# A change to a kernel

A Trainium2 kernel in raw Bass. Each change is traced through the code before it is run; then its result is given, and at the end why.

## The inputs

From the reference program:

~~~python
kernel_name = 'mk_adaln_ffn_d2_seqx_r4_87d449'
~~~

The reference program's inputs, by name, type and shape:

~~~text
x: float32 [64, 64, 1024]
cond_128: float32 [64, 128]
fside_S_0: float32 [64]
L0_cond_weight: float32 [64, 16, 9]
L0_cond_c_weight: float32 [64, 128]
L0_ffn_weight: float32 [1024, 1024]
L1_cond_W0: float32 [128, 128]
L1_cond_b0: float32 [128]
L1_cond_W1: float32 [128, 128]
L1_cond_b1: float32 [128]
L1_cond_W2: float32 [128, 8]
L1_cond_b2: float32 [8]
L1_cond_weight: float32 [8, 64, 64, 1]
L1_cond_bias_k: float32 [8, 64]
L1_ffn_W: float32 [1024, 1024]
L1_ffn_b: float32 [1024]
L1_ffn_A: float32 [1024, 32]
L1_ffn_Bmat: float32 [32, 1024]
L1_ffn_LiMEs: float32 [8, 32]
~~~

## The kernel

This version passes the check below. Parts that the changes do not touch are left out, as marked.

~~~python
from contextlib import ExitStack
import numpy as np
import concourse.bass as bass
from concourse import mybir
F32 = mybir.dt.float32
F16 = mybir.dt.float16
BF16 = mybir.dt.bfloat16
U32 = mybir.dt.uint32
I32 = mybir.dt.int32
ALU = mybir.AluOpType
ACT = mybir.ActivationFunctionType
AX = mybir.AxisListType
P = 128
# ... lines 14 to 19 left out
NT = B // 2
# ... lines 21 to 35 left out
RING = 6
ORD = 4
KEPT = NT - ORD
SAVED = NT - RING
ORDER = tuple(range(KEPT, NT)) + tuple(range(SAVED, KEPT)) + tuple(range(SAVED))
# ... lines 41 to 43 left out
W_ABS, W_BOUND, W_SUMS, W_SPLIT, W_TURN = 3, 12, 13, 14, 27
# ... lines 45 to 56 left out
def program(nc, x, x_phases, conv_taps, pack, w_nat, w_rows, w_q, mix_w, mix_rows, w_b, b_ffn, out):
    ctx = ExitStack()
    with ctx:
        ctx.enter_context(nc.allow_non_contiguous_dma(reason="small weights"))
        def sb(name, shape, dt):
            return ctx.enter_context(nc.sbuf_tensor(name, shape, dt))
        sems = {}
        def sem(name):
            if name not in sems:
                sems[name] = ctx.enter_context(nc.semaphore(name))
            return sems[name]
        def wait(eng, name, val):
            if val > 0:
                eng.wait_ge(sem(name), val)
# ... lines 71 to 84 left out
        x_in = sb("x_in", [P, 3, L], F32)
        x_ph = sb("x_ph", [P, 3, PHW], F32)
        x_split = sb("x_split", [P, 2, 2, PHW], F16)
        split_flat = x_split[:, :, :, :].rearrange("p s a n -> p (s a n)").bitcast(F32)
        x_part = split_flat[:, 0:2 * L].rearrange("p (a n) -> p a n", a=2)
        yb = sb("yb", [P, 2, 8, MB], F32)
        yv = sb("yv", [P, 8, MB], F32)
        yq_both = sb("yq_both", [P, 2, L], BF16)
        yq = yv[:, :, :].bitcast(F16).rearrange("p s (m w) -> p s m w", w=2)[:, :, :, 0]
        yqT = yq_both[:, :, :].rearrange("p a (s m) -> p a s m", s=PH)
        f_all = sb("f_all", [P, 2 * L + 8], F16)
        f_both = f_all[:, 0:2 * L].rearrange("p (a l) -> p a l", a=2)
        f16 = f_both[:, 0, :]
        abs_junk = f_all[:, L:2 * L].bitcast(BF16)
        phase_junk = f_all[:, L:2 * L + 8].bitcast(BF16)
        x1 = sb("x1", [P, 2, L], F32)
        wst = sb("wst", [P, 2, L], F32)
        wsc_b = sb("wsc_b", [P, L], F32)
        bias_b = sb("bias_b", [P, E], F32)
        x_more = sb("x_more", [P, 2, L], F32)
        row_bias = sb("row_bias", [P, L], F32)
        b_rank = row_bias[0:R, :]
        att_sets = x_more[:, 0, 0:8 * NT].rearrange("p (t s) -> p t s", s=8)
        ident = sb("ident", [P, P], F32)
# ... lines 109 to 114 stand in the diff
        pk = sb("pk", [P, PACK_W], F32)
        b_flat = sb("b_flat", [P, 256], F32)
        kw_flat = sb("kw_flat", [P, 256], F32)
        bias_flat = sb("bias_flat", [P, NL], F32)
        ybias = sb("ybias", [P, NT, GRP, 2], F32)
        agg_b = sb("agg_b", [B, CH], F32)
        mixb_row = sb("mixb_row", [NT, P], F32)
        row_ends = sb("row_ends", [NT, 3, P], F16)
        w_ends = sb("w_ends", [NL, 2, P], F16)
        b_ends = sb("b_ends", [P, 2, NL], F16)
        h0 = sb("h0", [HID, B], F32)
        h1 = sb("h1", [HID, B], F32)
        att = sb("att", [B, NK], F32)
        att_e = sb("att_e", [B, NK], F32)
        att_s = sb("att_s", [B, 4], F32)
        att_n = sb("att_n", [B, NK], F32)
        att_rep = sb("att_rep", [B, 8, NK, 2], F32)
        attT = sb("attT", [NK, B], F32)
        pair_of = sb("pair_of", [B, NT], F32)
        half_of = sb("half_of", [B, 2], F32)
        set_mask = sb("set_mask", [P, 8], F32)
        set_mask_s = sb("set_mask_s", [P, 8], F32)
        wq_max = sb("wq_max", [P, NL], F32)
        wq_scale = sb("wq_scale", [P, NL], F32)
# ... lines 139 to 147 left out
        s_exp = sb("s_exp", [P, 7], F32)
        s_up = sb("s_up", [P, 7], F32)
        s_down = sb("s_down", [P, 7], F32)
        w_sum = sb("w_sum", [P, NL], F32)
        w_max = sb("w_max", [P, 1], F32)
        w_top = sb("w_top", [1, 1], F32)
        w_exp = sb("w_exp", [P, 1], F32)
        w_up = sb("w_up", [P, 1], F32)
        w_down = sb("w_down", [P, 1], F32)
        rowmax = sb("rowmax", [P, 8], F32)
        chanmax = sb("chanmax", [8, CG], F32)
        chanmax_rep = sb("chanmax_rep", [P, PH, CG], F32)
        yscale = sb("yscale", [P, 8], F32)
        yinv = sb("yinv", [P, 8], F32)
        tok_junk = sb("tok_junk", [P, 8], F32)
        tok_scale = sb("tok_scale", [P, NT], F32)
        x_sum = sb("x_sum", [P, NT], F32)
        x_bound = sb("x_bound", [P, 2], F32)
        x_up = sb("x_up", [P, NT], F32)
        x_down = sb("x_down", [P, NT], F32)
        t_sum = sb("t_sum", [P, NT], F32)
        bound = sb("bound", [P, 2, NT], F32)
        t_up = sb("t_up", [P, NT], F32)
# ... lines 171 to 176 stand in the diff
        z_max = sb("z_max", [R, NT], F32)
        z_top = sb("z_top", [NT, 1], F32)
        z_col4 = sb("z_col4", [NT, 4], F32)
        z_both = sb("z_both", [P, 2, NT], F32)
        unscale_d, z_up = z_both[:, 0, :], z_both[:, 1, :]
        z_unit = sb("z_unit", [P, 2], F32)
        row_floor = sb("row_floor", [P, 2], F32)
        pair_down = sb("pair_down", [P, KEPT], F32)
        pair_top = sb("pair_top", [P, PAIRS], F32)
        pair_inv = sb("pair_inv", [P, KEPT], F32)
        gsm = sb("gsm", [P, 6, NJ], F32)
        gmx = sb("gmx", [P, 8], F32)
        g_top = sb("g_top", [2, 1], F32)
        gate = yb[:, 0, :, :].rearrange("p n (j e) -> p n j e", e=E)
        top8 = yv[:, 0, :].rearrange("p (j e) -> p j e", e=E)
        gateT = wsc_b[:, 0:P]
        ps = ctx.enter_context(nc.psum_tensor("ps", [P, 8 * 512], F32))
        def bank(n, k=1):
            return ps[:, n * 512:(n + k) * 512]
        ps_conv, ps_mix, ps_tr, ps_small, ps_dense = bank(0, 2), bank(2, 2), bank(4), bank(5), bank(6, 2)
        ps_trh = ps_tr.bitcast(F16)
        ps_g = bank(2, 4)
        ends_dram = nc.dram_tensor("ends_scratch", [3, NT, P], F16, kind="Internal").ap()
# ... lines 200 to 202 left out
        x2_dram = nc.dram_tensor("x2_scratch", [SAVED, P, L], F32, kind="Internal").ap()
# ... lines 204 to 261 left out
        def _(sp):
# ... lines 263 to 299 left out
            sp.dma_start(bias_b[:, :], b_ffn[0:E].rearrange("(a l) -> a l", a=1).to_broadcast([P, E])).then_inc(sem("b_loaded"), 16)
# ... lines 301 to 303 left out
            sp.dma_start(zT[64:ZW, :], aggb_dram.rearrange("(a n) -> a n", a=1).to_broadcast([ZR, NTOK])).then_inc(sem("agg_b_loaded"), 16)
# ... lines 305 to 308 left out
            def save_x2(t):
                wait(sp, "hi_ready", 2 * t + 2)
                sp.dma_start(x2_dram[t], ring[:, t % RING, :]).then_inc(sem(f"x2_moved{t % RING}"), 16)
# ... lines 312 to 342 left out
                    sp.wait_ge(sem("x1_ready"), 2 * NT)
                elif n < 6:
                    sp.wait_ge(sem("mix_ready"), 2 * NT)
                    sp.wait_ge(sem("x1sum_ready"), SPLIT)
                    sp.wait_ge(sem(f"x1_saved{n % 2}"), 16 * (NT // 2))
                elif n < NXB:
                    sp.wait_ge(sem("t_lo_ready"), 6)
                else:
                    sp.wait_ge(sem(f"xb_moved{n % NXB}"), 32 * (n // NXB))
                sp.wait_ge(sem(f"x1_saved{t % 2}"), 16 * (t // 2 + 1))
                sp.dma_start(xb(n), x1_dram[t]).then_inc(sem(f"xb_moved{n % NXB}"), 16)
            def fetch_x2(n):
                t = ORDER[n]
                if n < RING + ORD:
                    sp.wait_ge(sem("dense_ready"), 2 * (n - RING) + 2)
                else:
                    sp.wait_ge(sem("s_lo_ready"), 2 * ((n - RING - ORD) // 2 + 1))
                sp.wait_ge(sem(f"x2_moved{t % RING}"), 16 * (t // RING + 1))
                sp.dma_start(ring[:, x2_slot(n), :], x2_dram[t]).then_inc(sem(f"x2_moved{x2_slot(n)}"), 16)
            for c in range(1, NT + 3):
                if c == 3:
                    for t in range(5, SPLIT):
                        load_phases(t)
                if c >= 3 and c + LEAD + 1 < NT:
# ... lines 367 to 372 stand in the diff
                    load_x(c)
                if 0 <= c + 1 - W_ABS < NL:
                    load_w(c + 1 - W_ABS)
                if c + 2 in split_steps:
# ... lines 377 to 384 stand in the diff
                    load_t(1)
                if c == T_SCALE + 1:
                    load_t(2)
                if c == NT:
                    fetch_x1(0)
            sp.wait_ge(sem("row_parts_ready"), 2)
            sp.dma_start(rows_dram[0:2].rearrange("a (k n) -> k a n", n=P), w_ends[:, :, :]).then_inc(sem("scratch_saved"), 16)
            sp.dma_start(rows_dram[2:4].rearrange("a (p n) -> p a n", n=NL), b_ends[:, :, :]).then_inc(sem("scratch_saved"), 16)
            sp.wait_ge(sem("scratch_saved"), 48)
            for row, i in ((0, 0), (1, 1), (2, 0), (3, 2), (4, 3)):
                sp.dma_start(b_parts[3 * R + row:3 * R + row + 1, :], rows_dram[i:i + 1]).then_inc(sem("b_rows_loaded"), 16)
            for n in range(1, 6):
                fetch_x1(n)
            load_t(3)
            fetch_x2(6)
            fetch_x2(7)
            fetch_x1(6)
            fetch_x1(7)
            fetch_x2(8)
            fetch_x2(9)
            sp.wait_ge(sem("row_ends_ready"), 3)
            for i in range(3):
                sp.dma_start(ends_dram[i], row_ends[:, i, :]).then_inc(sem("scratch_saved"), 16)
# ... lines 408 to 417 left out
        def _(pe):
            mm, tr = nc.tensor.matmul, nc.tensor.transpose
            def wq_transposed(o):
# ... lines 421 to 425 left out
                for e in range(PH):
                    last = tr(bank(6 + o % 2).bitcast(F16)[:, e * P:(e + 1) * P], q[:, e, :, 0], identh[:, :])
                last.then_inc(sem("wqT_psum"), 1)
            def wq_scales_out(h):
# ... lines 430 to 434 left out
                for o in range(4 * h, 4 * h + 4):
                    last = mm(ps_mix[:, o * P:(o + 1) * P], wq_scale[:, o:o + 1].to_broadcast([P, P]), ident[:, :], start=True, stop=True)
                last.then_inc(sem("wsc_psum"), 1)
            def agg_weights(j):
# ... lines 439 to 442 left out
                for n in range(4 * j, 4 * j + 4):
                    o = n % 2 * 8 * NT
                    last = mm(agg_bank(n // 2)[:, o:o + 8 * NT], kw[:, n * P:(n + 1) * P], att_sets.rearrange("p t s -> p (t s)"), start=True, stop=True)
                last.then_inc(sem("agg_psum"), 1)
            def split_conv(t):
# ... lines 448 to 455 left out
                def part(i, g, o, k, w, view, first=False, last=False):
                    a, n = parts[i]
                    return mm(ps_conv[o, g * 2 * MB:(g + 1) * 2 * MB], conv_h[k, n, g, w.start + o.start:w.start + o.stop], xp[k, a, g, :, view],
# ... lines 459 to 472 left out
            def conv(t):
# ... lines 474 to 478 left out
                def part(g, o, k, w, view, first=False, last=False):
                    return mm(ps_conv[o, g * 2 * MB:(g + 1) * 2 * MB], conv_w[k, g, w.start + o.start:w.start + o.stop], xp[k, g, :, view],
# ... lines 481 to 494 left out
            def x_total(t):
                wait(pe, "xsum_ready", splits(t))
                wait(pe, "yinv_ready", t - LEAD)
                wait(pe, "x_scale_ready", 3 * splits(t - 1))
                top = x_sum[:, t:t + 1].bitcast(BF16)[:, 1:2]
                mm(ps_small[:, 140:141], ones_b[:, :], top, start=True, stop=True).then_inc(sem("x_total_psum"), 1)
            def batch_total(n):
                lo, hi = BATCHES[n]
                pe.wait_ge(sem("tile_sum_ready"), n + 1)
                wait(pe, "yinv_ready", hi)
                tops = t_sum[:, lo:hi].bitcast(BF16).rearrange("p (t w) -> p t w", w=2)[:, :, 1]
                mm(ps_small[:, 142:142 + hi - lo], ones_b[:, :], tops, start=True, stop=True).then_inc(sem("total_psum"), 1)
            def tokens_out(t):
# ... lines 508 to 511 left out
                for s in range(8):
                    o = 4 * (s % 2) + s // 2
                    last = tr(ps_trh[:, o * P:(o + 1) * P], yq[:, s, :], identh[:, :])
                last.then_inc(sem("yqT_psum"), 1)
            def mix(t):
# ... lines 517 to 523 left out
                for k in range(NL):
                    for j in range(2):
                        for e in range(2):
                            b, l = slice(e * CH, (e + 1) * CH), k * P + j * 64
                            last = mm(bank(2 + e)[j * 64:(j + 1) * 64, k * CH:(k + 1) * CH], x1[b, t % 2, l:l + 64], mixT[b, t, :],
                                      start=True, stop=True)
                last.then_inc(sem("mix_ready"), 2)
            def int_product(t, h, lo=0, hi=PH):
# ... lines 532 to 541 left out
                for p in range(lo, hi):
                    last = mm(acc_bank(t, h), yqT[:, t % 2, p, :], wqT[:, p, h * HALF:(h + 1) * HALF], start=p == 0, stop=p == PH - 1)
                if hi == PH:
                    last.then_inc(sem("acc_ready"), 1)
            def max_rows(t):
                wait(pe, "rowmax_ready", t + 1)
                wait(pe, "yinv_ready", t)
                wait(pe, "x_scale_ready", 3 * splits(min(t + LEAD, NT - 1)) - 2 if t >= 3 else 0)
                wait(pe, "bound_ready", len([hi for _, hi in BATCHES if hi <= t]))
                tr(ps_small[0:8, 0:P], rowmax[:, :], ident[:, :]).then_inc(sem("rowmaxT_ready"), 1)
            def max_back(t):
                wait(pe, "chanmax_ready", t + 1)
                tr(ps_small[:, 0:P], chanmax_rep[:, :, :].rearrange("p a c -> p (a c)"), ident[:, :]).then_inc(sem("max_psum"), 1)
            def z_bias_sums():
                pe.wait_ge(sem("z_w_ready"), 1)
                for n, c in ((0, 0), (1, 64)):
                    for k in range(NL):
                        last = mm(bank(7)[64:ZW, 0:1], z_w[:, k, c:c + ZR], ones16[:, 0:1],
                                  start=n == 0 and k == 0, stop=n == 1 and k == NL - 1)
                last.then_inc(sem("z_col_psum"), 1)
            def rank_pair(t):
# ... lines 563 to 574 left out
                if t < KEPT:
                    odd = x2_sums[:, s:s + 2, :, :].rearrange("p s c (a e) -> p s c a e", e=2)
                    def rows(k, group, first, end):
                        return mm(rank[group * R:group * R + R, 0:2 * P], z_f[:, k, 0:R], x2_sums[:, s:s + 2, k, :],
                                  start=first, stop=end, skip_group_check=True)
                    def experts(k, group, first, end):
                        o, cols = group * R, slice(0, P) if group == 3 else slice(2 * P, 3 * P)
                        return mm(rank[o:o + E, cols], z_f[:, k, R:ZR], odd[:, :, k, :, 1], start=first, stop=end, skip_group_check=True)
# ... lines 583 to 599 left out
                for k in range(NL):
                    mm(rank[0:ZW, 0:2 * P], z_w[:, k, :], x2_cols[:, s:s + 2, 0, k, :], start=k == 0, stop=False, skip_group_check=True)
                for k in range(NL):
                    o = 64 * (k % 2)
                    last = mm(rank[o:o + ZR, 0:2 * P], z_w[:, k, 0:ZR], x2_cols[:, s:s + 2, 1, k, :],
# ... lines 605 to 607 left out
            def logits_out(j):
# ... lines 609 to 613 left out
                return mm(ps_small[:, o:o + 2 * E], anchors[0:ZW, j, :, 1], gate_w[:, :], start=True, stop=True)
            def dense(n, h, lo=0, hi=NL):
# ... lines 616 to 627 left out
                for k in range(lo, hi):
                    for i, (a, w) in enumerate(((0, 0), (0, 1), (1, 0))):
                        last = mm(o, x2_cols[:, x2_slot(n), a, k, :], ffn_wT[:, w, k, h * HALF:(h + 1) * HALF],
# ... lines 631 to 633 left out
            def warm(n):
                for _ in range(n):
                    mm(bank(3), ones_b[:, :], ones_b[:, :].unsqueeze(1).to_broadcast([P, 4, P]), start=True, stop=True)
# ... lines 637 to 639 left out
            for g in range(GRP):
                last = mm(ps_small[:, 128 + g * B:128 + (g + 1) * B], pk[:, PACK["w_ctx"]][:, g * P:(g + 1) * P],
                          pk[:, PACK["condT"]], start=True, stop=True)
            last.then_inc(sem("ctx_psum"), 1)
            mm(bank(2)[:, 0:B], pk[:, PACK["mw0"]], pk[:, PACK["condT"]], start=True, stop=True).then_inc(sem("mlp_psum"), 1)
            warm(2)
            pe.wait_ge(sem("h_act"), 1)
            mm(bank(2)[:, 64:64 + B], pk[:, PACK["mw1"]], h0[:, :], start=True, stop=True).then_inc(sem("mlp_psum"), 1)
            warm(2)
            pe.wait_ge(sem("h_act"), 2)
            mm(bank(2)[0:B, 128:128 + NK], h1[:, :], pk[:, PACK["mw2"]], start=True, stop=True).then_inc(sem("mlp_psum"), 1)
# ... lines 651 to 653 left out
            mm(bank(3)[:, 0:NT], att_rep[:, :, :, :].rearrange("b s k e -> b (s k e)"), pair_of[:, :], start=True, stop=True).then_inc(sem("mlp_psum"), 1)
            tr(bank(2)[0:NK, 192:192 + B], att_n[:, :], ident[0:B, 0:B]).then_inc(sem("mlp_psum"), 1)
# ... lines 656 to 658 left out
            mm(bank(2)[0:B, 256:256 + CH], attT[:, :], pk[0:NK, PACK["mixb"]], start=True, stop=True).then_inc(sem("mlp_psum"), 1)
            tr(bank(2)[0:R, 384:384 + E], pk[0:E, PACK["limes"]], ident[0:E, 0:E]).then_inc(sem("mlp_psum"), 1)
# ... lines 661 to 678 left out
            int_product(0, 0)
            max_rows(2)
            int_product(0, 1)
            tokens_out(1)
            max_back(2)
            pe.wait_ge(sem("s_max_ready"), 9)
            tr(ps_small[0:9, 160:288], s_max[:, :], ident[:, :]).then_inc(sem("s_top_psum"), 1)
            conv(3)
            pe.wait_ge(sem("wqT_ready"), 7)
            int_product(1, 0, 0, 4)
            pe.wait_ge(sem("s_top_ready"), 1)
            pe.wait_ge(sem("yinv_ready"), 3)
            mm(ps_small[:, 300:309], s_top[:, 0:1].to_broadcast([9, P]), ident[0:9, 0:9], start=True, stop=True).then_inc(sem("s_top_psum"), 1)
            logits_at = {c: [] for c in range(W_BOUND + 2, NT)}
            j = 0
            for c in logits_at:
                while 2 * j + 2 <= z_done(c - 1) and len(logits_at[c]) < 2:
                    logits_at[c].append(j)
                    j += 1
            for c in range(3, NT):
                if 3 < c < SPLIT:
                    conv(c)
                elif c >= SPLIT:
# ... lines 702 to 711 stand in the diff
                    wait(pe, "yinv_ready", c)
                    for j in logits_at[c]:
                        logits_out(j)
                    int_product(c - 2, 0, 2, 4)
                elif c > 3:
                    int_product(c - 2, 0, 0, 4)
                else:
                    pe.wait_ge(sem("s_scale_ready"), 1)
# ... lines 720 to 725 stand in the diff
                    if c == BATCHES[n][1]:
# ... lines 727 to 732 stand in the diff
                int_product(c - 2, 1, 3, 8)
                max_back(c)
                tokens_out(c - 1)
                if c % 2 == 1 and c >= 5:
                    if c == W_TURN + 2:
                        pe.wait_ge(sem("row_parts_ready"), 1)
                    rank_pair(c - 5)
                if c == W_TURN:
                    pe.wait_ge(sem("w_sum_ready"), NL)
                    tr(rank_bank(0)[0:NL, 256:256 + P], w_sum[:, :], ident[:, :]).then_inc(sem("w_top_psum"), 1)
            dense(0, 0, 0, 4)
            batch_total(2)
            mix(NT - 3)
            dense(0, 0, 4, 8)
            int_product(NT - 2, 0)
            tokens_out(NT - 1)
            int_product(NT - 2, 1)
            dense(0, 1, 0, 5)
            mix(NT - 2)
            int_product(NT - 1, 0)
            int_product(NT - 1, 1)
            dense(0, 1, 5, 8)
            rank_pair(NT - 4)
# ... lines 756 to 763 left out
            logits_out(NJ - 2)
            logits_out(NJ - 1).then_inc(sem("logits_psum"), 1)
            dense(1, 1, 5, 8)
            dense(2, 0, 0, 3)
            pe.wait_ge(sem("gmax_ready"), 2)
            tr(ps_small[0:2, 0:P], gmx[:, 0:2], ident[:, :]).then_inc(sem("g_top_psum"), 1)
            dense(2, 0, 3, 6)
            pe.wait_ge(sem("gmax_ready"), 3)
            mm(ps_small[:, 128:130], g_top[:, 0:1].to_broadcast([2, P]), ident[0:2, 0:2], start=True, stop=True).then_inc(sem("g_top_psum"), 1)
            dense(2, 0, 6, 8)
            dense(2, 1)
            dense(3, 0)
            dense(3, 1, 0, 6)
            pe.wait_ge(sem("gate_ready"), 1)
            tr(ps_g[:, 0:P], gate[:, 7, :, :].rearrange("p j e -> p (j e)"), ident[:, :]).then_inc(sem("gateT_psum"), 1)
            dense(3, 1, 6, 8)
            pe.wait_ge(sem("gateT_ready"), 1)
            for i in range(4):
                for k in range(4):
                    q = slice(k * 32, (k + 1) * 32)
                    last = mm(bank(2 + k)[0:R, i * P:(i + 1) * P], limes_n[q, i, :], gateT[q, :], start=True, stop=True)
            last.then_inc(sem("pmix_psum"), 1)
            def z_max_out():
                pe.wait_ge(sem("z_max_ready"), 4)
# ... lines 788 to 796 stand in the diff
                if n == 0:
                    pe.wait_ge(sem("b_parts_ready"), 2)
                    pe.wait_ge(sem("b_rows_loaded"), 80)
                    pe.wait_ge(sem("z_rows_loaded"), 80)
                wait(pe, "delta_added", 2 * (n - 1))
                for h in range(2):
                    last = mm(delta_bank(n, h), z_parts[:, t * P:(t + 1) * P], b_parts[:, h * HALF:(h + 1) * HALF], start=True, stop=True)
                last.then_inc(sem("delta_ready"), 1)
            def x2_part(j, i, half):
                return lambda a, k: x_home(j, i)[:, a, (4 * half + k) * P:(4 * half + k + 1) * P]
            def s_part(j, i, s):
                return lambda a, k: s_home(j, i)[:, s, a, k * P:(k + 1) * P]
            def w_part_of(row, col):
                return lambda w, k: ffn_wT[:, w, 4 * row + k, col * HALF:(col + 1) * HALF]
            def t_part(r, col):
                return lambda w, k: t_home(k)[:, w, r, col * HALF:(col + 1) * HALF]
            def product(b, left, right, fresh, first=0, n=HALF):
                for k in range(4):
                    for i, (a, w) in enumerate(((0, 0), (0, 1), (1, 0))):
                        last = mm(b[:, 0:n], left(a, k), right(w, k)[:, first:first + n], start=fresh and k == 0 and i == 0, stop=k == 3 and i == 2, skip_group_check=True)
                last.then_inc(sem("prod_ready"), 1)
            def pair(j, deltas):
                sum_a, sum_b, sum_c = pair_banks(j)
                pe.wait_ge(sem("x_lo_ready"), 2 * j + 2)
# ... lines 821 to 870 left out
        def _(act):
# ... lines 872 to 913 left out
            def scale_rows(t):
                wait(act, "yinv_ready", t + 1)
# ... lines 916 to 947 left out
            def normalized(n):
                t, s = ORDER[n], x2_slot(n)
                act.wait_ge(sem(f"x2_moved{s}"), 16 * (len(range(s, SAVED, RING)) + n // RING))
# ... lines 951 to 1019 left out
            for c in range(3, NT):
# ... lines 1021 to 1027 left out
                if c == 3:
                    act.wait_ge(sem("zeros_ready"), 1)
                    A(zT[R:64, :].rearrange("p (a e) -> p a e", e=2)[:, :, 1], z_w[R:64, 0, 0:1].to_broadcast([64 - R, NTOK // 2]), ACT.Copy).then_inc(sem("zeros_ready"), 1)
# ... lines 1031 to 1118 left out
                    normalized(ORD + 2 * j + 4)
                    normalized(ORD + 2 * j + 5)
                    x_high(j + 2)
                for n in range(stored + due // 2, stored + due):
                    store(n)
                stored += due
                if j + 2 < PAIRS:
                    s_high(j + 2)
            store(NT - 2, slice(HALF, L), 4)
            store(NT - 1, slice(HALF, L), 5)
            store(NT - 2, slice(0, HALF), 7)
            store(NT - 1, slice(0, HALF // 2), 8)
            store(NT - 1, slice(HALF // 2, HALF), 9)
            for s in range(NXB):
                act.wait_ge(sem(f"xb_moved{s}"), 32 * len(range(s, NT, NXB)) + {(NT - 2) % NXB: 16, (NT - 1) % NXB: 32}.get(s, 0))
        @block.gpsimd
        def _(pool):
            g = nc.gpsimd
            g.memset(ones_b[:, :], 1.0).then_inc(sem("ones_ready"), 1)
            g.memset(ident[:, :], 0.0).then_inc(sem("ident_zero"), 1)
            g.memset(identb[:, :], 0.0).then_inc(sem("ident_zero"), 1)
            g.memset(identh[:, :], 0.0).then_inc(sem("ident_zero"), 1)
            pool.wait_ge(sem("ident_zero"), 3)
            for m in (ident, identb, identh):
# ... lines 1143 to 1148 stand in the diff
                s = wq_nat[:, o * L:(o + 1) * L]
                g.tensor_scalar(s, s, wq_inv[:, o:o + 1], MAGIC, ALU.mult, ALU.add).then_inc(sem("wq_rounded"), 1)
            for o in range(NL):
                wq_round(o)
            def add_layer0(t, h):
                wait(pool, "f_ready", 2 * t + h + 1)
                if h == 0:
                    wait(pool, f"x_loaded{t % 3}", 16 * (t // 3 + 1))
                    wait(pool, "mix_ready", 2 * t - 2)
                    wait(pool, "x1sum_ready", min(t - 1, SPLIT))
                    wait(pool, f"x1_saved{t % 2}", 16 * (t // 2))
                s = slice(h * HALF, (h + 1) * HALF)
                g.tensor_tensor(x1[:, t % 2, s], x_in[:, t % 3, s], f16[:, s], ALU.add).then_inc(sem("x1_ready"), 1)
            def phase_low(t):
                pool.wait_ge(sem("xh_ready"), splits(t))
                g.tensor_tensor(x_split[:, (t - SPLIT) % 2, 1, :], phases(t), x_split[:, (t - SPLIT) % 2, 0, :], ALU.subtract).then_inc(sem("xl_ready"), 1)
            def w_low(k):
                pool.wait_ge(sem("w_hi_ready"), k + 1)
                g.tensor_tensor(ffn_wT[:, 1, k, :], wst[:, k % 2, :], ffn_wT[:, 0, k, :], ALU.subtract).then_inc(sem("w_lo_ready"), 1)
            def t_sums(q, ops=(0, 1, 2, 3)):
                pool.wait_ge(sem("t_scaled"), 2 * q + 2)
                r0, r1 = t_stage(q, 0), t_stage(q, 1)
                lo, hi = slice(0, HALF), slice(HALF, L)
                for i, (o, a, b) in enumerate(((r0[:, lo], r0[:, hi], r0[:, lo]), (r0[:, hi], r1[:, hi], r0[:, hi]),
# ... lines 1173 to 1229 left out
        def _(dve):
            v = nc.vector
            chain = [0]
            def link(ins):
                chain[0] += 1
                ins.then_inc(sem("vector_chain"), 1)
                dve.wait_ge(sem("vector_chain"), chain[0])
# ... lines 1237 to 1239 left out
            v.tensor_copy(gate_w[R:ZR, 0:E], ident[R:ZR, R:ZR]).then_inc(sem("gate_w_ready"), 1)
            v.memset(s_max[:, :], 0.0).then_inc(sem("s_max_zeroed"), 1)
            v.memset(chanmax_rep[:, :, :], 0.0).then_inc(sem("s_max_zeroed"), 1)
            of_pairs = ident[0:B, 0:B].rearrange("b (t e) -> b t e", e=2)
            link(v.tensor_reduce(pair_of[:, :], of_pairs, AX.X, ALU.add))
            link(v.tensor_reduce(half_of[:, :], of_pairs.rearrange("b t e -> b e t"), AX.X, ALU.add))
            link(v.tensor_reduce(set_mask[:, :].rearrange("p (g b) -> p b g", b=2), ident[:, :].rearrange("p (b g c) -> p b g c", b=2, c=CG), AX.X, ALU.add))
            def wq_maxima(o):
                dve.wait_ge(sem(f"wq_loaded{o}"), 16)
                v.tensor_reduce(wq_max[:, o:o + 1], wq_nat[:, o * L:(o + 1) * L], AX.X, ALU.max, apply_absolute_value=True).then_inc(sem("wq_max_ready"), 1)
# ... lines 1250 to 1255 left out
            def channel_bias():
                dve.wait_ge(sem("ctx_psum"), 1)
                link(v.tensor_tensor(ybias[:, :, :, :], ps_small[:, 128:128 + GRP * B].rearrange("p (g t b) -> p t g b", g=GRP, b=2),
                                     pk[:, PACK["fside"]].unsqueeze(1).unsqueeze(3).to_broadcast([P, NT, GRP, 2]), ALU.add))
            def attention_logits():
# ... lines 1261 to 1263 left out
                v.tensor_reduce(att_s[:, 0:1], att[:, :], AX.X, ALU.max, negate=True).then_inc(sem("att_logits_ready"), 1)
            def attention():
                dve.wait_ge(sem("att_exp_ready"), 1)
                link(v.tensor_reduce(att_s[:, 1:2], att_e[:, :], AX.X, ALU.add))
                link(v.reciprocal(att_s[:, 2:3], att_s[:, 1:2]))
                link(v.tensor_scalar(att_n[:, :], att_e[:, :], att_s[:, 2:3], None, ALU.mult))
                v.tensor_tensor(att_rep[:, :, :, :], att_n[:, :].unsqueeze(1).unsqueeze(3).to_broadcast([B, 8, NK, 2]),
                                half_of[:, :].unsqueeze(1).unsqueeze(1).to_broadcast([B, 8, NK, 2]), ALU.mult).then_inc(sem("att_logits_ready"), 1)
            def attention_sets():
                dve.wait_ge(sem("mlp_psum"), 4)
                v.tensor_tensor(att_sets, bank(3)[:, 0:NT].unsqueeze(2).to_broadcast([P, NT, 8]),
                                set_mask[:, :].unsqueeze(1).to_broadcast([P, NT, 8]), ALU.mult).then_inc(sem("att_logits_ready"), 1)
            def small_maxima():
# ... lines 1277 to 1281 left out
                for n, src in zip((0, 1, 2, 3, 4, 5, 7, 8), (pk[:, PACK["w8"]], pk[:, PACK["a"]], pk[0:E, PACK["limes"]], b_flat[:, :], bias_flat[:, :],
                                                             agg_b[:, :], kw_flat[:, :], wq_max[:, :])):
                    v.tensor_reduce(s_max[0:{2: E, 5: B}.get(n, P), n:n + 1], src, AX.X, ALU.max, apply_absolute_value=True).then_inc(sem("s_max_ready"), 1)
            def small_scales():
                dve.wait_ge(sem("s_top_psum"), 2)
                link(v.tensor_scalar(scal[:, 0:1], ps_small[:, 307:308], 1.0, None, ALU.mult))
                link(v.tensor_scalar(f_scal[:, 0:1], ps_small[:, 308:309], 1.01 * L * QMAX, None, ALU.mult))
                link(v.tensor_scalar(s_exp[:, :], ps_small[:, 300:307], 1e-20, None, ALU.max))
# ... lines 1290 to 1303 left out
            def conv_bias(t):
# ... lines 1305 to 1308 left out
                bias = ybias[:, t, :, :].rearrange("p g b -> p (g b)").unsqueeze(2).to_broadcast([P, 8, MB])
# ... lines 1310 to 1317 left out
            def row_max(t):
                wait(dve, "yb_ready", t + 1)
                wait(dve, "rowmaxT_ready", t)
                v.tensor_reduce(rowmax[:, :], yb[:, t % 2, :, :], AX.X, ALU.max, apply_absolute_value=True).then_inc(sem("rowmax_ready"), 1)
            def chan_max(t):
# ... lines 1323 to 1326 left out
                link(v.tensor_reduce(chanmax[:, :], ps_small[0:8, 0:P].rearrange("p (a c) -> p c a", a=PH), AX.X, ALU.max))
                v.tensor_tensor(chanmax_rep[0:8, :, :], ps_small[0:8, 0:P].rearrange("p (a c) -> p a c", a=PH),
                                chanmax[:, :].unsqueeze(1).to_broadcast([8, PH, CG]), ALU.max).then_inc(sem("chanmax_ready"), 1)
            def scales(t):
                wait(dve, "max_psum", t + 1)
                v.tensor_scalar(yscale[:, :], ps_small[:, 0:8], 1.0 / QMAX, 1e-30, ALU.mult, ALU.max).then_inc(sem("scale_ready"), 1)
                v.tensor_tensor_reduce(tok_junk[:, :], ps_small[:, 0:8], (set_mask if t < SPLIT else set_mask_s)[:, :], scale=1.0 / QMAX, scalar=0.0,
# ... lines 1334 to 1336 left out
                v.reciprocal(yinv[:, :], yscale[:, :]).then_inc(sem("yinv_ready"), 1)
# ... lines 1338 to 1345 left out
            def phase_bound(t):
                dve.wait_ge(sem("x_total_psum"), splits(t))
                v.tensor_scalar(x_bound[:, 0:1], ps_small[:, 140:141], 1e-17, None, ALU.max).then_inc(sem("x_scale_ready"), 1)
# ... lines 1349 to 1364 left out
            def batch_bound(n):
                lo, hi = BATCHES[n]
                dve.wait_ge(sem("total_psum"), n + 1)
                v.tensor_scalar(bound[:, 0, lo:hi], ps_small[:, 142:142 + hi - lo], scal[:, 0:1], 1e-20, ALU.mult, ALU.max).then_inc(sem("bound_ready"), 1)
# ... lines 1369 to 1374 left out
            def w_abs(k):
                dve.wait_ge(sem(f"w_loaded{k % 2}"), 16 * (k // 2 + 1))
                v.tensor_reduce(w_part[:, k:k + 1], wst[:, k % 2, :], AX.X, ALU.add, apply_absolute_value=True).then_inc(sem("w_abs_ready"), 1)
# ... lines 1378 to 1386 left out
            def rank_out(t):
                if t < KEPT:
# ... lines 1389 to 1396 left out
                    v.tensor_tensor(z_lo[0:R, :], rank[2 * R:3 * R, 0:2 * P], zT[64:64 + R, cols], ALU.add).then_inc(sem("vector_chain"), 1)
                    v.tensor_tensor(z_lo[R:ZR, 0:P], rank[3 * R:3 * R + E, 0:P], odd[64 + R:ZW, :], ALU.add).then_inc(sem("vector_chain"), 1)
                    dve.wait_ge(sem("vector_chain"), chain[0])
                    link(v.tensor_tensor(z_lo[0:R, :], rank[R:2 * R, 0:2 * P], z_lo[0:R, :], ALU.add))
                    v.tensor_tensor(odd[R:ZR, :], rank[2 * R:2 * R + E, 2 * P:3 * P], z_lo[R:ZR, 0:P], ALU.add).then_inc(sem("z_ready"), 1)
                    v.tensor_tensor(zT[0:R, cols], rank[0:R, 0:2 * P], z_lo[0:R, :], ALU.add).then_inc(sem("z_ready"), 1)
                    return
                for i in range(2):
# ... lines 1405 to 1409 left out
                    link(v.scalar_tensor_tensor(z_lo[:, 0:P], rank_bank(t)[64:ZW, i * P:(i + 1) * P], t_down[64:ZW, t + i:t + i + 1], zT[64:ZW, cols],
                                           ALU.mult, ALU.add))
                    v.scalar_tensor_tensor(zT[0:ZR, cols], rank_bank(t)[0:ZR, i * P:(i + 1) * P], t_down[0:ZR, t + i:t + i + 1],
                                           z_lo[:, 0:P], ALU.mult, ALU.add).then_inc(sem("z_ready"), 1)
# ... lines 1414 to 1416 left out
            def pair_scales():
                each = t_down[:, 0:KEPT].rearrange("p (j e) -> p j e", e=2)
                link(v.tensor_tensor(pair_top[:, :], each[:, :, 0], each[:, :, 1], ALU.max))
                link(v.tensor_scalar(pair_down[:, :].rearrange("p (j e) -> p j e", e=2), pair_top[:, :].unsqueeze(2).to_broadcast([P, PAIRS, 2]),
# ... lines 1421 to 1423 left out
            def row_scales():
                link(v.tensor_scalar(z_unit[:, 0:1], s_down[:, 1:2], s_down[:, 2:3], s_down[:, 3:4], ALU.mult, ALU.mult))
                link(v.tensor_scalar(z_unit[:, 0:1], z_unit[:, 0:1], 2.0 ** (TOP + 1) * 16.0 / R, None, ALU.mult))
                link(v.tensor_scalar(z_unit[:, 1:2], z_unit[:, 0:1], 2.0 ** -TOP, None, ALU.mult))
# ... lines 1428 to 1458 left out
            conv_bias(2)
            scales(1)
            row_max(2)
            dve.wait_ge(sem("wsc_psum"), 2)
            dve.wait_ge(sem("wsc_ready"), 1)
            v.tensor_copy(wsc_b[:, HALF:L], bank(3)).then_inc(sem("wsc_ready"), 1)
            small_maxima()
            chan_max(2)
            layer0(0, 0)
            dve.wait_ge(sem("s_top_psum"), 1)
            v.tensor_reduce(s_top[:, :], ps_small[0:9, 160:288], AX.X, ALU.max).then_inc(sem("s_top_ready"), 1)
            scales(2)
            layer0(0, 1)
            conv_bias(3)
            small_scales()
            for c in range(3, NT):
                if c == W_TURN + 1:
                    dve.wait_ge(sem("w_top_psum"), 3)
                if c == W_TURN + 2:
                    row_parts(w_ends, rank_bank(0)[0:NL, 256:256 + P], w_up[0:NL, 0:1])
                if SPLIT <= c + LEAD - 1 < NT:
                    scale_phases(c + LEAD - 1)
                if c >= 6 and c % 2 == 0:
# ... lines 1482 to 1496 stand in the diff
                if c == W_BOUND + 1:
                    dve.wait_ge(sem("w_top_psum"), 2)
                    link(v.tensor_scalar(w_exp[:, :], ps_small[:, 300:301], 1e-20, None, ALU.max))
                    link(v.tensor_scalar(w_exp[:, :].bitcast(U32), w_exp[:, :].bitcast(U32), EXPMASK, None, ALU.bitwise_and))
                    v.tensor_scalar(w_up[:, :].bitcast(I32), w_exp[:, :].bitcast(I32), -1.0, float((253 + TOP) << 23), ALU.mult, ALU.add).then_inc(sem("w_scale_ready"), 1)
                    v.tensor_scalar(w_down[:, :].bitcast(I32), w_exp[:, :].bitcast(I32), float(-((TOP - 1) << 23)), None, ALU.add).then_inc(sem("w_scale_ready"), 1)
                layer0(c - 2, 0)
                chan_max(c)
                if SPLIT <= c + LEAD < NT:
                    phase_scale(c + LEAD)
                for n in range(2):
                    if c == BATCHES[n][1]:
                        batch_scale(n)
                low(c - 3, 0)
                layer0(c - 2, 1)
                scales(c)
                low(c - 3, 1)
                for n in range(3):
                    if c == BATCHES[n][1] - 1:
                        batch_sums(n)
                if 0 <= c - W_ABS < NL:
                    w_abs(c - W_ABS)
                if c == 3:
# ... lines 1520 to 1523 left out
                if c == W_BOUND - 2:
                    delta_weights()
                if c == W_BOUND - 1:
                    dve.wait_ge(sem("w_abs_ready"), NL)
                    v.tensor_reduce(w_max[:, :], w_part[:, :], AX.X, ALU.max).then_inc(sem("w_max_ready"), 1)
# ... lines 1529 to 1557 left out
            logits = ps_small[:, 256:512].rearrange("p (j w e) -> p j w e", w=2, e=E)
# ... lines 1559 to 1563 left out
            link(v.tensor_tensor(h_log, h_log, bias_b[:, 0:E].unsqueeze(1).to_broadcast([P, NJ, E]), ALU.add))
            v.tensor_reduce(gmx[:, 0:1], h_log, AX.XY, ALU.max, apply_absolute_value=True).then_inc(sem("gmax_ready"), 1)
            v.tensor_reduce(gmx[:, 1:2], d_log, AX.XY, ALU.max, apply_absolute_value=True).then_inc(sem("gmax_ready"), 1)
            dve.wait_ge(sem("g_top_psum"), 1)
            v.tensor_reduce(g_top[:, :], ps_small[0:2, 0:P], AX.X, ALU.max).then_inc(sem("gmax_ready"), 1)
# ... lines 1569 to 1571 left out
            link(v.tensor_scalar(gmx[:, 4:6], ps_small[:, 128:130], 1e-6, None, ALU.max))
# ... lines 1573 to 1576 left out
            link(v.tensor_reduce(gsm[:, 0, :], lg, AX.X, ALU.max))
            v.tensor_tensor(lg, lg, gsm[:, 0, :].unsqueeze(2).to_broadcast([P, NJ, E]), ALU.subtract).then_inc(sem("gate_in_ready"), 1)
            dve.wait_ge(sem("gate_exp_ready"), 1)
            link(v.tensor_reduce(gsm[:, 1, :], ex, AX.X, ALU.add))
            link(v.reciprocal(gsm[:, 2, :], gsm[:, 1, :]))
            link(v.tensor_tensor(pr, ex, gsm[:, 2, :].unsqueeze(2).to_broadcast([P, NJ, E]), ALU.mult))
# ... lines 1583 to 1585 left out
            v.tensor_tensor(mk, pr, top8[:, :, 1:2].to_broadcast([P, NJ, E]), ALU.subtract).then_inc(sem("gate_in_ready"), 1)
# ... lines 1587 to 1590 left out
            link(v.tensor_reduce(gsm[:, 3, :], wt, AX.X, ALU.add))
            link(v.tensor_scalar(gsm[:, 4, :], gsm[:, 3, :], 1e-9, None, ALU.add))
            link(v.reciprocal(gsm[:, 5, :], gsm[:, 4, :]))
            v.tensor_tensor(gt, wt, gsm[:, 5, :].unsqueeze(2).to_broadcast([P, NJ, E]), ALU.mult).then_inc(sem("gate_ready"), 1)
            fold(2, 0)
            fold(2, 1)
            def z_product(k):
                dve.wait_ge(sem("pmix_psum"), 1)
                zk = zT[0:R, k * 1024:(k + 1) * 1024].rearrange("p (a e) -> p a e", e=2)
                v.tensor_tensor(zk, zk, ps_g[0:R, k * 512:(k + 1) * 512].unsqueeze(2).to_broadcast([R, 512, 2]), ALU.mult).then_inc(sem("z_mixed"), 1)
            def z_maxima(i, k):
                dve.wait_ge(sem("z_mixed"), i + 1)
                v.tensor_reduce(z_max[:, 8 * k:8 * k + 8], zT[0:R, k * 1024:(k + 1) * 1024].rearrange("p (t c) -> p t c", c=P),
                                AX.X, ALU.max, apply_absolute_value=True).then_inc(sem("z_max_ready"), 1)
            def ends():
                dve.wait_ge(sem("agg_b_loaded"), 32)
                v.tensor_scalar(row_ends[:, 0, :], mixb_row[:, :], z_col4[:, 3:4], None, ALU.mult).then_inc(sem("row_ends_ready"), 1)
                v.tensor_scalar(row_ends[:, 2, :], z_col4[:, 2:3].to_broadcast([NT, P]), s_down[0:NT, 4:5], None, ALU.mult).then_inc(sem("row_ends_ready"), 1)
                dve.wait_ge(sem("row_ends_ready"), 2)
                v.scalar_tensor_tensor(row_ends[:, 1, :], mixb_row[:, :], z_col4[:, 3:4], row_ends[:, 0, :], ALU.mult, ALU.subtract).then_inc(sem("row_ends_ready"), 1)
            def z_scale(k):
                zk = zT[0:R, k * 1024:(k + 1) * 1024].rearrange("p (t c) -> p t c", c=P)
                v.tensor_tensor(zk, zk, z_up[0:R, 8 * k:8 * k + 8].unsqueeze(2).to_broadcast([R, 8, P]), ALU.mult).then_inc(sem("z_scaled"), 1)
# ... lines 1614 to 1635 left out
                    dve.wait_ge(sem("pair_folded"), 7 * j + after)
                wait(dve, "delta_added", deltas)
                t = ORDER[n]
                buf = xb(n)[:, h * HALF:(h + 1) * HALF]
                v.scalar_tensor_tensor(buf, src, unscale[:, t:t + 1], buf, ALU.mult, ALU.add).then_inc(sem("pair_folded"), 1)
            fold(3, 0)
            z_product(3)
            z_maxima(0, 3)
            z_product(0)
            pair_fold(0, 0)
            z_maxima(1, 0)
            z_product(1)
            pair_fold(0, 1)
            z_maxima(2, 1)
            z_product(2)
            pair_fold(0, 2)
            z_maxima(3, 2)
            pair_fold(0, 3, after=3)
            fold(3, 1)
            pair_fold(0, 4, after=2)
            dve.wait_ge(sem("z_top_psum"), 1)
            link(v.tensor_reduce(z_top[:, :], ps_small[0:NT, 0:R], AX.X, ALU.max))
            link(v.tensor_scalar(z_top[:, :], z_top[:, :], 1e-20, None, ALU.max))
# ... lines 1659 to 1665 stand in the diff
            link(v.tensor_scalar(z_both[:, :, :].rearrange("p a t -> p (a t)"), ps_small[:, 128:128 + 2 * NT], 1.0, None, ALU.mult))
            z_scale(3)
            ends()
            pair_fold(0, 6)
            z_low(0, 3)
            pair_fold(1, 0)
            pair_fold(1, 1)
            pair_fold(1, 2)
            add_delta(0, 7)
            pair_fold(1, 3, after=3)
            add_delta(1, 7)
            pair_fold(1, 4, after=2)
            add_delta(2, 7)
            z_scale(0)
            pair_fold(1, 5, after=1)
            add_delta(3, 7)
            pair_fold(1, 6)
            for j in range(2, PAIRS - 1):
                late = j >= THREES
                n = 2 * min(j, THREES) + 3 * max(j - THREES, 0)
                own = n + 2 >= ORD + 2 * j
                pair_fold(j, 0)
                add_delta(n, 7 * j + (1 if own else 0))
# ... lines 1689 to 1767 left out
~~~

## The check

Each version is built for the chip and then run in the instruction-level simulator with its race detector on. The run must end, and the outputs must be finite and agree with the reference within bounds. A version can fail by a data race, a semaphore race, a deadlock, NaN or inf, wrong values, a read of memory that it has not written, or a refusal by the build. The simulator fills memory that was never written with NaN and refuses most reads of bytes that still belong to an earlier tile. The race detector takes semaphore waits and drains, with what follows from them, as order. Queue order serves between TensorE's matmuls and transposes, except in the row-tile case below; on another engine it does not order a compute instruction's write after an earlier compute instruction's read, whatever the distance. It also counts as data races, when nothing orders them, two engines on one PSUM bank and 32-partition quadrant, reads included; two matmuls from different row tiles of one tiling mode into one bank and quadrant; and two Pool instructions in which different Q7 cores both read or both write the same 16 partitions, the cores being counted from each operand's start partition. A wait on an engine's compute instruction covers its earlier compute instructions. Most reads of SBUF or PSUM bytes last written under another tensor's name are refused, padding included.

## Change 1, to the kernel above

~~~diff
--- before.py
+++ after.py
@@ -109,6 +109,7 @@
         identb = sb("identb", [P, P], BF16)
         identh = sb("identh", [P, P], F16)
         ones16 = sb("ones16", [P, 1], F16)
+        ones32 = sb("ones32", [P, 1], F32)
         ones_b = sb("ones_b", [P, P], BF16)
         conv_w = sb("conv_w", [P, GRP, 16 * CG], F32)
         conv_h = sb("conv_h", [P, 2, GRP, 16 * CG], F16)
@@ -171,6 +172,7 @@
         t_down = sb("t_down", [P, NT], F32)
         unscale = sb("unscale", [P, NT], F32)
         z_lo = sb("z_lo", [ZR, 2 * P], F32)
+        z_diag = z_lo[0:NT, 0:2 * NT].rearrange("p (i t) -> p i t", i=2)
         gate_w = sb("gate_w", [ZW, 2 * E], F32)
         limes_n = sb("limes_n", [P, 4, R], F32)
         b_parts = sb("b_parts", [3 * R + 5, L], F16)
@@ -367,6 +369,8 @@
                     load_phases(c + LEAD + 1)
                 if c >= 3:
                     save_x1(c - 3)
+                if c >= 4 and c - 4 < SAVED:
+                    save_x2(c - 4)
                 if c == 2:
                     load_phases(4)
                 if 3 <= c < NT:
@@ -377,8 +381,6 @@
                     load_w(NL + split_steps.index(c + 2))
                 if c + 1 in sum_steps:
                     load_ws(sum_steps.index(c + 1))
-                if c >= 4 and c - 4 < SAVED:
-                    save_x2(c - 4)
                 if c == T_SCALE - 2:
                     load_t(0)
                 if c == T_SCALE:
@@ -702,10 +704,6 @@
                     split_conv(c)
                 if c == 5:
                     z_bias_sums()
-                if c == W_BOUND + 1:
-                    pe.wait_ge(sem("w_max_ready"), 1)
-                    wait(pe, "yinv_ready", c)
-                    tr(ps_small[0:1, 160:288], w_max[:, :], ident[:, :]).then_inc(sem("w_top_psum"), 1)
                 mix(c - 3)
                 if c > W_BOUND + 1:
                     int_product(c - 2, 0, 0, 2)
@@ -720,6 +718,10 @@
                 if c == W_BOUND + 1:
                     pe.wait_ge(sem("w_max_ready"), 2)
                     mm(ps_small[:, 300:301], w_top[:, 0:1].to_broadcast([1, P]), ident[0:1, 0:1], start=True, stop=True).then_inc(sem("w_top_psum"), 1)
+                if c == W_BOUND:
+                    pe.wait_ge(sem("w_max_ready"), 1)
+                    wait(pe, "yinv_ready", c)
+                    tr(ps_small[0:1, 160:288], w_max[:, :], ident[:, :]).then_inc(sem("w_top_psum"), 1)
                 if SPLIT <= c + LEAD < NT:
                     x_total(c + LEAD)
                 for n in range(2):
@@ -727,6 +729,8 @@
                         batch_total(n)
                 int_product(c - 2, 0, 4, 8)
                 int_product(c - 2, 1, 0, 3)
+                if c == W_BOUND:
+                    pe.wait_ge(sem("w_max_ready"), 2)
                 if c == W_BOUND + 1:
                     pe.wait_ge(sem("w_scale_ready"), 2)
                 max_rows(c)
@@ -788,9 +792,7 @@
                 tr(ps_small[0:NT, 0:R], z_max[:, :], ident[0:R, 0:R]).then_inc(sem("z_top_psum"), 1)
             def z_top_out():
                 pe.wait_ge(sem("z_top_ready"), 1)
-                for i in range(2):
-                    last = mm(ps_small[:, 128 + i * NT:128 + (i + 1) * NT], z_col4[:, i:i + 1].to_broadcast([NT, P]), ident[0:NT, 0:NT], start=True, stop=True)
-                last.then_inc(sem("z_top_psum"), 1)
+                mm(ps_small[:, 128:128 + 2 * NT], ones32[0:NT, :].to_broadcast([NT, P]), z_diag.rearrange("p i t -> p (i t)"), start=True, stop=True).then_inc(sem("z_top_psum"), 1)
             def delta(n):
                 t = ORDER[n]
                 pe.wait_ge(sem("z_parts_ready"), (t // 8 + 1) % 4 + 1)
@@ -1143,6 +1145,7 @@
                 g.affine_select(out=m[:, :], in_=m[:, :], compare_op=ALU.not_equal, fill=1.0, base=0,
                                 pattern=[[-1, P]], channel_multiplier=1).then_inc(sem("ident_ready"), 1)
             g.memset(ones16[:, :], 1.0)
+            g.memset(ones32[:, :], 1.0)
             g.memset(z_w[:, :, :], 0.0).then_inc(sem("zeros_ready"), 1)
             def wq_round(o):
                 pool.wait_ge(sem("wq_scaled"), 2 * o + 2)
@@ -1482,15 +1485,15 @@
                     rank_out(c - 6)
                 if c > 3:
                     conv_bias(c)
-                if c == W_BOUND + 1:
-                    dve.wait_ge(sem("w_top_psum"), 1)
-                    v.tensor_reduce(w_top[:, :], ps_small[0:1, 160:288], AX.X, ALU.max).then_inc(sem("w_max_ready"), 1)
                 row_max(c)
                 for n in range(2):
                     if c == BATCHES[n][1]:
                         dve.wait_ge(sem("total_psum"), n + 1)
                 if SPLIT <= c + LEAD < NT:
                     phase_bound(c + LEAD)
+                if c == W_BOUND:
+                    dve.wait_ge(sem("w_top_psum"), 1)
+                    v.tensor_reduce(w_top[:, :], ps_small[0:1, 160:288], AX.X, ALU.max).then_inc(sem("w_max_ready"), 1)
                 for n in range(2):
                     if c == BATCHES[n][1]:
                         batch_bound(n)
@@ -1659,7 +1662,9 @@
             link(v.tensor_scalar(z_top[:, :].bitcast(U32), z_top[:, :].bitcast(U32), EXPMASK, None, ALU.bitwise_and))
             link(v.tensor_scalar(z_col4[:, 0:1], z_top[:, :], z_unit[0:NT, 1:2], row_floor[0:NT, 1:2], ALU.mult, ALU.max))
             link(v.tensor_scalar(z_col4[:, 2:3].bitcast(I32), z_col4[:, 0:1].bitcast(I32), -1.0, float(254 << 23), ALU.mult, ALU.add))
-            v.tensor_scalar(z_col4[:, 1:2], z_col4[:, 2:3], z_unit[0:NT, 0:1], None, ALU.mult).then_inc(sem("z_top_ready"), 1)
+            link(v.tensor_scalar(z_col4[:, 1:2], z_col4[:, 2:3], z_unit[0:NT, 0:1], None, ALU.mult))
+            v.tensor_tensor(z_diag, ident[0:NT, 0:NT].unsqueeze(1).to_broadcast([NT, 2, NT]),
+                            z_col4[:, 0:2].unsqueeze(2).to_broadcast([NT, 2, NT]), ALU.mult).then_inc(sem("z_top_ready"), 1)
             link(v.tensor_scalar(z_col4[:, 3:4], z_col4[:, 2:3], w_down[0:NT, 0:1], None, ALU.mult))
             pair_fold(0, 5, after=1)
             dve.wait_ge(sem("z_top_psum"), 2)
~~~

### Trace

1. Hunks in order.
 - `ones32` [P,1] F32, new SBUF.
 - `z_diag`, a view of `z_lo[0:NT, 0:2*NT]`.
 - SP: `save_x2(c - 4)` moves from after `load_x`, `load_w` and `load_ws` to just after `save_x1(c - 3)`.
 - PE: the `w_max` transpose into `ps_small[0:1, 160:288]` (bank 5) leaves c = W_BOUND+1 = 13, before `mix`. It enters c = 12, after the first int_product part. Its `yinv_ready` wait goes with it.
 - PE: a `w_max_ready` 2 wait before `max_rows` at c = 12.
 - PE: two z_top matmuls become one, [32,128] by [32,64], into `ps_small[:, 128:192]`.
 - Pool: memset of `ones32`.
 - DVE: the `w_top` reduce moves from c = 13 before `row_max` to c = 12 after `phase_bound`.
 - DVE: `z_col4[:, 1:2]` becomes a link, and a tensor_tensor writes `z_diag` and raises `z_top_ready`.

2. Shapes. `z_maxima` fills 8 columns for each k in 0..3, so NT = 32. `z_max` is [R, NT], and rank groups at `group * R` reach group 3, so R = 32. The gate view and `E` give E = 8, hence ZR = 40. `z_diag` takes 32 of 40 partitions and 64 of 256 columns of `z_lo`, which is in bounds. `ones32` adds 4 bytes per partition.

3. Is `ones32` written before PE reads it? Pool writes it just before `g.memset(z_w...)` and before every `wq_round` and `add_layer0`. The latter raise `x1_ready` from Pool, and the x1 data feed `mix` on PE hundreds of instructions before `z_top_out`. A wait on a later Pool instruction covers the memset.

4. Does the single matmul compute the same values? Column i·32+t is the sum over p of 1.0 · ident[p,t] · z_col4[p,i], which is z_col4[t,i]. The old pair produced z_col4[t,i] in column 128+i·32+t. The reader takes `ps_small[:, 128:128 + 2 * NT]` in (a t) order, so it matches. The off-diagonal terms are finite times zero. All operands are F32 at partition 0, with 64 columns in one bank.

5. Can writing `z_diag` race with earlier reads of `z_lo`? The printed users of `z_lo` are the DVE rank_out instructions. DVE queue order alone does not order the write after those reads. The `link` on `z_col4[:, 1:2]` stands immediately before the write, however, and its wait covers every earlier DVE instruction. That link also orders the read of `z_col4[:, 0:2]`. PE waits `z_top_ready` 1, now raised by the `z_diag` write. `z_top_psum` still gets one increment, and DVE waits for 2 before going on, which orders PE's read of `z_diag` before later DVE writes.

6. SP move. `save_x2(t)` waits only on `hi_ready` 2t+2. At c = 4 it waits for tile 0, whose `mix(0)` is PE step 3. It now stands before `load_x(4)` (used by the layer-0 add at step 6) and `load_w(2)` (reduced by `w_abs(2)` at step 5). At c = 9 it waits for tile 5 (mix at step 8), ahead of `load_w(7)`, used at step 10. At c = 29 it waits for tile 25 (mix at step 28), with `load_x(29)` used at step 31. The split loads are for step c+2 and the `load_ws` for step c+1. Nothing now held back is used at step c-1 or c, so no cycle forms. The phase loads still precede it. Slots are freed earlier, not later.

7. Transpose at c = 12. `w_abs(7)` runs at DVE step 10, and `w_max` is reduced at the end of step 11, giving `w_max_ready` 1. PE waits for that and for `yinv_ready` 12, which `scales(11)` raises. So DVE's printed bank 5 reads of step 11 are finished. DVE's step 12 `conv_bias` and `row_max` work on the conv result and `yb`, not on these columns. The write is ordered.

8. Can DVE read `ps_small[0:1, 160:288]` while PE writes bank 5? After the transpose PE may issue `x_total(12+LEAD)` and, if 12 ends a batch, `batch_total`. DVE waits `total_psum` under the same batch condition, and `phase_bound` waits `x_total_psum` under the same SPLIT condition. Both stand before the reduce. Logits start at c = 14. The next bank 5 write is `max_rows(12)`, held by the new `w_max_ready` 2 wait. Its waits for `x_scale_ready` and `bound_ready` are met by DVE instructions that need nothing from `max_rows(12)`. No overlap and no cycle.

9. At c = 13 the removed block took `wait(pe, "yinv_ready", 13)` away. The matmul into `ps_small[:, 300:301]` keeps only `w_max_ready` 2, met in the middle of DVE step 12, before `chan_max(12)` and `scales(12)` read bank 5. Does anything else hold it? PE issues `mix(10)` earlier in step 13, writing all of banks 2 and 3. DVE step 12 ends with `low(9, 1)` after `scales(12)`; if it reads tile 9's mix result from PSUM, `mix(10)` has to wait for it, and that wait covers `scales(12)`. The waits of `mix` and the body of `low` are in lines left out, so this closure rests on a data dependence and not on a printed line.

10. The rest of step 13: `w_top` was written at step 12, and the matmul waits 2. DVE's read of column 300 waits `w_top_psum` 2, after `phase_bound`; `max_rows(13)` still waits `w_scale_ready` 2. Increments of `w_top_psum` stay ordered 1, 2, 3, and those of `w_max_ready` 1, 2.

11. Weighing. The riskiest access is the column 300 matmul at c = 13. A bank 5 conflict with `scales(12)` would be a data race, but the reuse of banks 2 and 3 by `mix(10)` after `low(9, 1)` should order it. The `w_top` read is closed by the new `w_max_ready` 2 wait, and `z_diag` by the link before it. The forecast is a pass, with a data race as the remaining risk.

Verdict before the run: it passes the check (chance of passing: 80 in 100).

### Result

The version failed with a data race.

~~~text
PsumBankConflict: PSUM bank conflict (core 0): PE WRITE(ps) and the earlier DVE READ(ps) both use PSUM bank 5, partitions 0-31, and nothing orders them: the earlier instruction is DVE instruction #264 and engine PE is only synchronized with DVE instructions through #262.
Prior Instruction I-9123 : DVE TENSOR_TENSOR_REDUCE out=[dt.float32@tok_junk_set:[[8, 128], [1, 8]], dt.float32@tok_scale_set+12:[[32, 128], [1, 1]]] in=[dt.float32@ps_set+2560:[[4096, 128], [1, 8]], dt.float32@set_mask_s_set:[[8, 128], [1, 8]], 0, 0.007874015748031496] isa_opcode=174 verify=True op_name=TENSOR_TENSOR_REDUCE rd1_en=True subdim=0 shape=CustomDveShape.TTSS imm2=0.0 row=1 perf_max=0 stateful=False 
Current Instruction I-2172 :  PE Matmult wait:S[w_max_ready]>=2 out=[dt.float32@ps_set+2860:[[4096, 128], [1, 1]]] in=[dt.float32@ident_set:[[128, 1], [1, 1]], dt.float32@w_top_set:[[1, 1], [0, 128]]] start_tensor_calc=True stop_tensor_calc=True tile_size=(32, 128) tile_position=(0, 0)  update:S[w_top_psum]++1
~~~

## Trying a fix

Step 9 found the access: the matmul into column 300 (2860 − 2560) at c = 13. Its closure through `mix(10)` fails: PE knows DVE through #262, whereas the `scales(12)` read (`tok_scale` + 12) is #264. The moved `yinv_ready` wait left this gap; step 13 needs its own.

~~~diff
--- before.py
+++ after.py
@@ -718,4 +718,5 @@
                 if c == W_BOUND + 1:
                     pe.wait_ge(sem("w_max_ready"), 2)
+                    wait(pe, "yinv_ready", c)
                     mm(ps_small[:, 300:301], w_top[:, 0:1].to_broadcast([1, P]), ident[0:1, 0:1], start=True, stop=True).then_inc(sem("w_top_psum"), 1)
                 if c == W_BOUND:
~~~

At c = 13 the wait asks for the count that `scales(12)` raises after its bank 5 reads, so the matmul follows them. `max_rows(13)` already needs that count, and `max_back(12)` is issued in step 12, so no cycle is expected. The moved transpose keeps its own wait. The remaining risk is a later fault, in the save order or `z_diag`, hidden by this stop; a pass is likely. Chance of passing: 88 in 100.

The patched version passed the check.

The run confirms that the matmul had to be ordered after the reads of `scales(12)`, which `yinv_ready` 13 does; the patched version was not run on a chip. The wait cures the fault and keeps the earlier transpose and reduce. It gives up letting this matmul issue before `scales(12)` ends. The `w_max_ready` 2 wait beside it is redundant, and was so before the patch, since PE already takes the same wait in step 12 before `max_rows(12)`. The save order and `z_diag` passed only together with the rest.

## Why change 1 failed

A wait covers an engine's instructions only up to the one that raises the awaited count. Before the change, `w_max_ready` 2 was raised in DVE step 13, so it covered `scales(12)`; the reduce now stands ahead of it in step 12. The `yinv_ready` 13 wait of the removed block covered `scales(12)` as well, and the change lost both.

The Trainium skill's PSUM page says the hardware neither arbitrates nor stalls when TensorE writes and VectorE reads one bank and quadrant: it raises `PSUM_COLLISION`, and readers mostly get wrong data. A chip would be harmed whenever the two overlap; not run.

The trace in hindsight. Step 9 went wrong in its closure: it supposed a wait in the left-out lines of `mix` that would cover `scales(12)`, and no printed line says so.

The printed code was enough to doubt it. The only wait beside the matmul was `pe.wait_ge(sem("w_max_ready"), 2)`. `max_rows(t)`, which also writes bank 5, carries its own `wait(pe, "yinv_ready", t)` although it follows `mix(c - 3)` in the same step. The removed block carried such a wait too, though it stood before `mix(c - 3)`. Step 11 repeated that closure when it said that the reuse of banks 2 and 3 should order the two, and the forecast of a pass rested on it.

The reasoning of steps 7 and 8 for the transpose at c = 12 holds: it has `yinv_ready` 12 and the new wait before `max_rows`, and the patched version keeps both.

To carry over. When a semaphore's increment moves earlier on its engine, recheck every wait on it for the accesses that it used to cover and no longer does, reads of a shared PSUM bank among them. When a block is removed, check what else orders the instructions left behind that relied on its waits.
